# A change to a kernel

A Trainium2 kernel in Tile for eight cores. Each change is traced through the code before it is run; then its result is given, and at the end why.

## The inputs

From the reference program:

~~~python
kernel_name = 'mk_adj_resnorm_d2_adj_r2_a623fd'
_drawn_inputs = setup_float32
def setup_float32(seed: int=0):
    np.random.seed(seed)
    _w = jnp.asarray
    def _rec_inputs():
        import jax
        import jax.numpy as jnp
        _gk = jax.random.key(0)
        x = -0.000929 + 1 * jax.random.normal(jax.random.fold_in(_gk, 1), (8192, 64), jnp.float32)
        _a = jax.random.bernoulli(jax.random.fold_in(_gk, 2), 0.000488281, (8192, 8192))
        _a = jnp.logical_or(_a, jnp.swapaxes(_a, -1, -2))
        _a = jnp.logical_or(_a, jnp.eye(8192, dtype=bool))
        _af = _a.astype(jnp.float32)
        adj = _af
        return (x, adj)
    x, adj = _rec_inputs()
    def _L0_gnn_setup():
        import jax, jax.numpy as jnp
        import numpy as np
        N, D_IN, D_OUT = (8192, 64, 64)
        AVG_DEG = 32.0
        L2_EPS = 1e-12
        key = jax.random.key(0)
        kx, ka, kw, kb = jax.random.split(key, 4)
        X = jax.random.normal(kx, (N, D_IN), dtype=jnp.float32)
        adj = (jax.random.uniform(ka, (N, N)) < AVG_DEG / N).astype(jnp.float32)
        bound = 1.0 / np.sqrt(2 * D_IN)
        W = jax.random.uniform(kw, (2 * D_IN, D_OUT), dtype=jnp.float32, minval=-bound, maxval=bound)
        b = jax.random.uniform(kb, (D_OUT,), dtype=jnp.float32, minval=-bound, maxval=bound)
        return {'X': X, 'adj': adj, 'W': W, 'b': b}
    _L0_gnn_all = _L0_gnn_setup()
    _L0_gnn_in = {k: v for k, v in _L0_gnn_all.items() if k in ('W', 'b')}
    del _L0_gnn_all
    def _L1_gnn_setup():
        import jax, jax.numpy as jnp
        import numpy as np
        N = 8192
        F = 64
        O = 64
        key = jax.random.key(0)
        k1, k2, k3 = jax.random.split(key, 3)
        features = jax.random.normal(k1, (N, F), dtype=jnp.float32)
        adj = jax.random.uniform(k2, (N, N), dtype=jnp.float32)
        W = jax.random.normal(k3, (O, 2 * F), dtype=jnp.float32)
        return {'features': features, 'adj': adj, 'W': W}
    _L1_gnn_all = _L1_gnn_setup()
    _L1_gnn_in = {k: v for k, v in _L1_gnn_all.items() if k in ('W',)}
    del _L1_gnn_all
    return {'x': x, 'adj': adj, 'L0_gnn_W': _L0_gnn_in['W'], 'L0_gnn_b': _L0_gnn_in['b'], 'L1_gnn_W': _L1_gnn_in['W']}
def setup_float32(seed=0):
    import zlib
    import numpy as np
    out = dict(_drawn_inputs(seed))
    spreads = {}
    factors = {'L0_gnn_b': 2.874}
    for name, (base, spread) in spreads.items():
        noise = np.random.default_rng([zlib.crc32(name.encode()), seed]).standard_normal(out[name].shape)
        drawn = base * np.exp(spread * noise) if base else spread * noise
        out[name] = jnp.asarray(drawn.astype(out[name].dtype))
    for name, factor in factors.items():
        out[name] = (out[name] * factor).astype(out[name].dtype)
    return out
def setup_inputs():
    return {k: jnp.asarray(v).astype(jnp.bfloat16) for k, v in setup_float32(0).items()}
~~~

## The kernel

This version passes the check below.

~~~python
from concourse import mybir, masks
import concourse.bass as bass
from concourse.libnrt import PhysicalAddress, get_dma_mask_from_physical, logical_to_physical_core_id
def input_shard_spec():
    return {"adj": (("core_a", "core_b", "hbm"), None), "x": (("core_a", "core_b", "hbm"), None)}
def kernel(tc, ins, outs):
    nc = tc.nc
    bf, f32 = mybir.dt.bfloat16, mybir.dt.float32
    OP = mybir.AluOpType
    AF = mybir.ActivationFunctionType
    x, adj, W0, b0, W1 = (ins[k] for k in ("x", "adj", "L0_gnn_W", "L0_gnn_b", "L1_gnn_W"))
    out = outs[0]
    GROUPS = [list(range(8))]
    NB = 32
    adj_r = adj[:, :].rearrange("(hr g i l) (a c) -> hr l g a i c", hr=2, g=4, i=32, l=4, a=4)
    adj_v = adj[:, :].rearrange("(hr gp g i l) (a s h c) -> hr l h gp a i g s c", hr=2, gp=2, g=2, i=32, l=4, a=4, s=2, h=2)
    x_v = x[:, :].rearrange("(h p l) f -> p h (l f)", h=2, p=128)
    out_v = out[:, :].rearrange("(c h p l) f -> h p c (l f)", c=8, h=2, p=128)
    ENG = {mybir.EngineType.DVE, mybir.EngineType.PE, mybir.EngineType.Activation, mybir.EngineType.Pool, mybir.EngineType.SP}
    with (
        tc.tile_pool(name="const", bufs=1) as cp,
        tc.tile_pool(name="ld", bufs=5) as lp,
        tc.tile_pool(name="adjT", bufs=1) as ap_,
        tc.tile_pool(name="work", bufs=3) as wp,
        tc.tile_pool(name="pset", bufs=1, space=bass.MemoryType.PSUM) as pset,
        tc.tile_pool(name="pacc", bufs=2, space=bass.MemoryType.PSUM) as pacc,
        tc.tile_pool(name="pm", bufs=2, space=bass.MemoryType.PSUM) as pm,
    ):
        xo = cp.tile([128, 8, 64], bf, name="xo")
        w0s = cp.tile([64, 2, 64], bf, name="w0s")
        w1r = cp.tile([64, 128], bf, name="w1r")
        bias = cp.tile([128, 64], bf, name="bias")
        nc.sync.dma_start(out=xo[:].rearrange("p (h l) f -> p h (l f)", h=2), in_=x_v)
        nc.scalar.dma_start(out=w0s[:], in_=W0[:, :].rearrange("(t k) n -> k t n", t=2))
        eps = cp.tile([128, 1], f32, name="eps")
        warm = cp.tile([128, 1], f32, name="warm")
        nc.vector.memset(eps[:], 1e-5)
        nc.scalar.activation(out=warm[:], in_=eps[:], func=AF.Sqrt)
        nc.scalar.dma_start(out=bias[:], in_=b0[None, :].to_broadcast([128, 64]))
        nc.scalar.dma_start(out=w1r[:], in_=W1[:, :])
        yall = [cp.tile([128, 8, 64], bf, name=f"ya{k}") for k in range(8)]
        xw = cp.tile([128, 8, 8, 65], bf, name="xw")
        og = [cp.tile([128, 8, 256], bf, name=f"og{h}") for h in range(2)]
        xwo = cp.tile([128, 8, 65], bf, name="xwo")
        z0 = cp.tile([128, 8, 64], f32, name="z0")
        d2 = cp.tile([128, 8], f32, name="d2")
        e2 = cp.tile([128, 8], f32, name="e2")
        identb = cp.tile([128, 128], bf, name="identb")
        identf = cp.tile([128, 128], f32, name="identf")
        zero = cp.tile([128, 128], bf, name="zero")
        w1c = cp.tile([64, 2, 64], f32, name="w1c")
        ob = [cp.tile([128, 4, 64], bf, name=f"ob{h}") for h in range(2)]
        ms_cm = tc.manual_schedule(engines=ENG)
        ms_cm.__enter__()
        masks.make_identity(nc, identb[:])
        masks.make_identity(nc, identf[:])
        cc_cm = tc.collective(replica_groups=GROUPS, shared_outs=[y[:] for y in yall] + [xw[:], og[0][:], og[1][:]], sems=11)
        cc = cc_cm.__enter__()
        nc.gpsimd.memset(xwo[:, :, 64:65], 1.0)
        nc.vector.memset(zero[:], 0.0)
        xto_p = pset.tile([64, 8, 128], bf, name="xto_p", tag="s0")
        xto = cp.tile([64, 8, 128], bf, name="xto")
        for k in range(8):
            nc.tensor.transpose(out=xto_p[:, k, :], in_=xo[:, k, :], identity=identb[:])
        nc.scalar.copy(out=xto[:, 0:4, :], in_=xto_p[:, 0:4, :])
        nc.vector.tensor_copy(out=xto[:, 4:8, :], in_=xto_p[:, 4:8, :])
        zo_p = [pset.tile([128, 8, 64], f32, name=f"zo_p{t}", tag=f"s{1 + t}") for t in range(2)]
        for t in range(2):
            for k in range(8):
                nc.tensor.matmul(out=zo_p[t][:, k, :], lhsT=xto[:, k, :], rhs=w0s[:, 1 - t, :], start=True, stop=True)
        nc.scalar.copy(out=xwo[:, 0:4, 0:64], in_=zo_p[0][:, 0:4, :])
        nc.vector.tensor_copy(out=xwo[:, 4:8, 0:64], in_=zo_p[0][:, 4:8, :])
        inc = cc.remote_dma_broadcast_einops(
            xw[:].rearrange("p e k f -> p (e k f)"), xwo[:].rearrange("p k f -> p (k f)"), remote_sem=cc.sems[8],
            repeat="R (m e) f -> S (R m) (e f)", sizes={"e": 8},
        )
        cc.wait_inc(cc.sems[8], inc, acquire=[xw[:]])
        def setup2():
            nc.vector.tensor_tensor(
                out=z0[:], in0=zo_p[1][:], in1=bias[:].unsqueeze(1).to_broadcast([128, 8, 64]), op=OP.add
            )
            wcen = cp.tile([64, 2, 64], f32, name="wcen")
            st, mv = cp.tile([64, 2, 6], f32, name="wst"), cp.tile([64, 2, 2], f32, name="wmv")
            w1p = pm.tile([64, 2, 64], f32, name="w1p", tag="m")
            nc.vector.tensor_copy(out=wcen[:, 0, :], in_=w1r[:, 64:128])
            nc.vector.tensor_tensor(out=wcen[:, 1, :], in0=w1r[:, 0:64], in1=identf[0:64, 0:64], op=OP.add)
            for t in range(2):
                nc.vector.bn_stats(out=st[:, t, :], in_=wcen[:, t, :])
            for t in range(2):
                nc.vector.bn_aggr(out=mv[:, t, :], in_=st[:, t, :])
            for t in range(2):
                nc.vector.tensor_scalar(out=wcen[:, t, :], in0=wcen[:, t, :], scalar1=mv[:, t, 0:1], scalar2=None, op0=OP.subtract)
            for t in range(2):
                nc.tensor.transpose(out=w1p[:, t, :], in_=wcen[:, t, :], identity=identf[0:64, 0:64])
            nc.scalar.copy(out=w1c[:], in_=w1p[:])
            for j in range(4):
                acc2.append(pset.tile([128, 512], f32, name=f"acc2{j}", tag=f"s{j}"))
                nc.tensor.matmul(out=acc2[j][:, 0:128], lhsT=zero[:], rhs=zero[:], start=True, stop=False, skip_group_check=True)
        acc2 = []
        def a2(rb):
            return acc2[rb // 2][:, 64 * (rb % 2):64 * (rb % 2) + 64]
        adjT = [ap_.tile([128, NB, 128], f32, name=f"aT{k}") for k in range(8)]
        aTb = [
            t[:].rearrange("p t i -> p (t i)").bitcast(bf).rearrange("p (t i two) -> p t i two", t=NB, two=2) for t in adjT
        ]
        st8 = [dict() for _ in range(8)]
        def wt(rb, name, shape, dt=f32):
            st8[rb][name] = wp.tile(shape, dt, name=name)
            return st8[rb][name]
        def load_t(rb, j):
            A = lp.tile([128, 2, 2, 256], f32, name="A")
            if rb < 7 or j < 2:
                nc.sync.dma_start(out=A[:].rearrange("p g s c -> p (g s c)").bitcast(bf), in_=adj_r[rb // 4, rb % 4, j])
            else:
                for g in range(2):
                    for c in range(2):
                        nc.sync.dma_start(out=A[:, g, c].bitcast(bf), in_=adj_v[rb // 4, rb % 4, j - 2, 1][:, :, g, c])
            st8[rb][j] = A
        def tr(rb, j, half):
            A = st8[rb][j]
            if rb < 7 or j < 2:
                nc.vector.transpose(
                    out=adjT[rb][:, 16 * half:16 * half + 16, 32 * j:32 * j + 32].rearrange("p t (s m) -> p t s m", s=2),
                    in_=A[:].rearrange("p s h (m t) -> h p t s m", t=16)[half],
                )
            else:
                t0 = 16 * (j - 2) + 8 * half
                nc.vector.transpose(
                    out=adjT[rb][:, t0:t0 + 8, 64:128].rearrange("p t (g i) -> p t g i", g=2),
                    in_=A[:].rearrange("p g s (m t) -> p t g (s m)", t=16)[:, 8 * half:8 * half + 8],
                )
        def cols(rb, k, e):
            return aTb[rb][:, 16 * (k // 4) + 2 * e + k % 4 // 2, :, k % 2]
        def l1(rb, h, lo=0, hi=8):
            if (h, lo) == (0, 0):
                st8[rb]["acc"] = pacc.tile([128, 65], f32, name="acc")
                nc.tensor.matmul(out=st8[rb]["acc"][:], lhsT=identb[:], rhs=xwo[:, rb, :], start=True, stop=False)
            acc = st8[rb]["acc"]
            for e in range(lo, hi):
                for k in range(4 * h, 4 * h + 4):
                    nc.tensor.matmul(
                        out=acc[:], lhsT=cols(rb, k, e), rhs=xw[:, e, k, :], start=False, stop=(k == 7 and e == 7)
                    )
        def ln_a0(rb):
            d1 = wt(rb, "d1", [128, 1])
            nc.vector.tensor_scalar(out=d1[:], in0=st8[rb]["acc"][:, 64:65], scalar1=1.0, scalar2=None, op0=OP.max)
        def ln_a(rb, fast):
            acc, d1 = st8[rb]["acc"], st8[rb]["d1"]
            z, zr = wt(rb, "z", [128, 64]), wt(rb, "zr", [128, 64])
            sq, ss, rn = wt(rb, "sq", [128, 64]), wt(rb, "ss", [128, 1]), wt(rb, "rn", [128, 1])
            nc.vector.scalar_tensor_tensor(out=z[:], in0=z0[:, rb, :], scalar=d1[:], in1=acc[:, 0:64], op0=OP.mult, op1=OP.add)
            nc.scalar.activation(out=zr[:], in_=z[:], func=AF.Relu)
            if fast:
                nc.vector.scalar_tensor_tensor(out=sq[:], in0=z[:], scalar=0.0, in1=z[:], op0=OP.max, op1=OP.mult, accum_out=ss[:])
            else:
                nc.scalar.activation(out=sq[:], in_=zr[:], func=AF.Square, accum_out=ss[:])
            nc.scalar.activation(out=rn[:], in_=ss[:], func=AF.Sqrt)
            nc.scalar.copy(out=d2[:, rb:rb + 1], in_=acc[:, 64:65])
            nc.gpsimd.tensor_scalar(out=e2[:, rb:rb + 1], in0=d2[:, rb:rb + 1], scalar1=d2[:, rb:rb + 1], scalar2=1e-5, op0=OP.mult, op1=OP.mult)
        def ln_n(rb):
            n = wt(rb, "n", [128, 1])
            nc.vector.scalar_tensor_tensor(
                out=n[:], in0=st8[rb]["d1"][:], scalar=1e-12, in1=st8[rb]["rn"][:], op0=OP.mult, op1=OP.max
            )
        def ln_b(rb):
            s = st8[rb]
            u, n, e1 = wt(rb, "u", [128, 64]), s["n"], wt(rb, "e1", [128, 1])
            nc.vector.scalar_tensor_tensor(out=u[:], in0=xo[:, rb, :], scalar=n[:], in1=s["zr"][:], op0=OP.mult, op1=OP.add)
            nc.vector.tensor_scalar(out=e1[:], in0=n[:], scalar1=n[:], scalar2=1e-5, op0=OP.mult, op1=OP.mult)
        def ln_c(rb):
            s = st8[rb]
            st, rs = wt(rb, "st", [128, 6]), wt(rb, "rs", [128, 1])
            nc.vector.bn_stats(out=st[:], in_=s["u"][:].unsqueeze(2).to_broadcast([128, 64, 2]))
            nc.scalar.activation(out=rs[:], in_=st[:, 2:3], func=AF.Sqrt, scale=1.0 / 64, bias=s["e1"][:])
        def ln_d(rb):
            nc.vector.reciprocal(out=st8[rb]["rs"][:], in_=st8[rb]["rs"][:])
        def pe_t(rb):
            ut_p = pm.tile([64, 128], f32, name="ut_p", tag="m")
            nc.tensor.transpose(out=ut_p[:], in_=st8[rb]["u"][:], identity=identf[:])
            st8[rb]["ut_p"] = ut_p
        def act_ut(rb):
            ut, ut_p = wt(rb, "ut", [64, 128]), st8[rb]["ut_p"]
            nc.scalar.copy(out=ut[:], in_=ut_p[:])
        def pe_y(rb):
            y_p = pm.tile([128, 64], f32, name="y_p", tag="m")
            nc.tensor.matmul(out=y_p[:], lhsT=st8[rb]["ut"][:], rhs=w1c[:, 0, :], start=True, stop=True)
            st8[rb]["y_p"] = y_p
        def send_y(rb):
            y_p = st8[rb]["y_p"]
            ymine = wt(rb, "ymine", [128, 64], bf)
            nc.scalar.activation(out=ymine[:], in_=y_p[:], func=AF.Copy, scale=st8[rb]["rs"][:])
            ya = yall[rb]
            inc = cc.remote_dma_broadcast_einops(
                ya[:].rearrange("p e f -> p (e f)"), ymine[:], remote_sem=cc.sems[rb],
                repeat="R (m e) f -> S (R m) (e f)", sizes={"e": 8},
            )
            cc.wait_inc(cc.sems[rb], inc, acquire=[ya[:]])
        def pe_s0(rb):
            rd = wt(rb, "rd", [128, 1])
            nc.gpsimd.tensor_scalar(out=rd[:], in0=st8[rb]["rs"][:], scalar1=d2[:, rb:rb + 1], scalar2=None, op0=OP.mult)
        def pe_s1(rb):
            s_p = pm.tile([128, 64], f32, name="s_p", tag="m")
            nc.tensor.matmul(out=s_p[:], lhsT=st8[rb]["ut"][:], rhs=w1c[:, 1, :], start=True, stop=True)
            st8[rb]["s_p"] = s_p
        def act_own(rb):
            s_p = st8[rb]["s_p"]
            own = wt(rb, "own", [128, 64], bf)
            nc.scalar.activation(out=own[:], in_=s_p[:], func=AF.Copy, scale=st8[rb]["rd"][:])
        def pe_s2(rb):
            nc.tensor.matmul(out=a2(rb), lhsT=identb[:], rhs=st8[rb]["own"][:], start=False, stop=False, skip_group_check=True)
        def l2(k, rb):
            for e in range(8):
                nc.tensor.matmul(
                    out=a2(rb), lhsT=cols(rb, k, e), rhs=yall[k][:, e, :],
                    start=False, stop=(k == 7 and e == 7), skip_group_check=True,
                )
        for rb in range(8):
            for g in range(4):
                load_t(rb, g)
        pid = nc.sync.partition_id()
        def run(kq):
            for k, q in kq:
                l2(k, q)
        done = set()
        SLOW, FAST = (0, 1, 3, 3, 4, 5), (0, 1, 2, 2, 3, 4)
        STEPS = [[h + d for d in (SLOW if p < 4 else FAST)] for p, h in enumerate((13, 19, 27, 34, 43, 50, 58))]
        SENT = [st[5] // 2 for st in STEPS]
        SLOT = 46
        WAIT = 3
        def todo(s, wait):
            return [
                (k, q) for k in range(7) for q in range(8)
                if (k, q) not in done and s >= SENT[k] + wait and s >= 4 * q + (3 if q < 7 else 2 + k // 4)
            ]
        def pairs(r):
            done.update(r)
            run(r)
        def dve(step):
            for p in range(7):
                for j in range(6):
                    if step == STEPS[p][j]:
                        (ln_a0, lambda p: ln_a(p, p >= 4), ln_n, ln_b, ln_c, ln_d)[j](p)
                        if j == 3 and p < 6:
                            pe_t(p)
                        if j == 4 and p < 6:
                            act_ut(p)
        left = 0
        for s in range(31):
            t, j = divmod(s, 4)
            left = SLOT + min(0, left)
            for half in range(2):
                tr(t, j, half)
                dve(2 * s + half)
            if s == 2:
                setup2()
            for p in range(6):
                if s == SENT[p]:
                    pe_y(p)
                    send_y(p)
                    pe_s0(p)
                    pe_s1(p)
                    act_own(p)
                    left -= 18
            if t < 7 and j == 3:
                l1(t, 0)
                l1(t, 1)
                left -= 64
            if t == 7 and j == 2:
                l1(t, 0)
                left -= 32
            for p in range(6):
                if s == SENT[p] + 1:
                    pe_s2(p)
            r = todo(s, WAIT)[:max(0, left // 8)]
            left -= 8 * len(r)
            pairs(r)
        tr(7, 3, 0)
        dve(62)
        pe_t(6)
        act_ut(6)
        l1(7, 1, 0, 4)
        pe_y(6)
        send_y(6)
        pe_s0(6)
        tr(7, 3, 1)
        l1(7, 1, 4, 8)
        ln_a0(7)
        ln_a(7, True)
        r = todo(31, 0)
        r.sort(key=lambda kq: (kq[0] == 6, kq))
        pairs(r[:6])
        pe_s1(6)
        act_own(6)
        ln_n(7)
        ln_b(7)
        ln_c(7)
        ln_d(7)
        pe_s0(7)
        pairs(r[6:10])
        pe_t(7)
        act_ut(7)
        pairs(r[10:12])
        pe_y(7)
        send_y(7)
        pe_s1(7)
        act_own(7)
        pe_s2(6)
        pairs(r[12:])
        pe_s2(7)
        assert len(done) == 56
        run([(7, q) for q in range(8)])
        n2 = [dict() for _ in range(4)]
        def stat(j):
            s = n2[j]
            s["st"] = cp.tile([128, 2, 3], f32, name=f"st2{j}")
            s["rs"] = cp.tile([128, 2], f32, name=f"rs2{j}")
            s["nb"] = cp.tile([128, 2], f32, name=f"nb2{j}")
            nc.vector.bn_stats(
                out=s["st"][:].rearrange("p h c -> p (h c)"), in_=acc2[j][:, 0:128].rearrange("p (h f) -> p f h", h=2)
            )
            for h in range(2):
                nc.scalar.activation(
                    out=s["rs"][:, h:h + 1], in_=s["st"][:, h, 2:3], func=AF.Sqrt, scale=1.0 / 64,
                    bias=e2[:, 2 * j + h:2 * j + h + 1],
                )
        def norm(j):
            s = n2[j]
            nc.vector.reciprocal(out=s["rs"][:], in_=s["rs"][:])
            if j < 3:
                nc.vector.scalar_tensor_tensor(
                    out=s["nb"][:], in0=s["st"][:, :, 1], scalar=-1.0, in1=s["rs"][:], op0=OP.mult, op1=OP.mult
                )
            for h in range(2):
                o = ob[j // 2][:, 2 * (j % 2) + h, :]
                if h == 0 or j == 3:
                    nc.vector.tensor_scalar(
                        out=o, in0=a2(2 * j + h), scalar1=s["st"][:, h, 1:2], scalar2=s["rs"][:, h:h + 1],
                        op0=OP.subtract, op1=OP.mult,
                    )
                else:
                    nc.scalar.activation(
                        out=o, in_=a2(2 * j + h), func=AF.Identity, scale=s["rs"][:, h:h + 1], bias=s["nb"][:, h:h + 1]
                    )
        def send(h):
            for arm in tc.SwitchCoreId([mybir.EngineType.Pool], n=128):
                rank = arm.logical % 8
                dst = logical_to_physical_core_id(arm.logical - rank)
                to = PhysicalAddress.from_phys(dst)
                mask = get_dma_mask_from_physical(int(arm) % 128, dst)
                cc.remote_dma(
                    og[h][:, rank, :], ob[h][:].rearrange("p a f -> p (a f)"), remote_sem=cc.sems[9 + h],
                    pid=to.pnc, routing_id=to.rid, dma_engine_mask=mask,
                )
                if rank == 0:
                    total = sum(
                        bin(get_dma_mask_from_physical(logical_to_physical_core_id(arm.logical + r), dst)).count("1")
                        for r in range(8)
                    )
                    cc.wait_inc(cc.sems[9 + h], total, acquire=[og[h][:]])
        stat(0)
        stat(1)
        norm(0)
        stat(2)
        norm(1)
        send(0)
        stat(3)
        norm(2)
        norm(3)
        send(1)
        cc_cm.__exit__(None, None, None)
        ms_cm.__exit__(None, None, None)
        with tc.If(pid == 0):
            for h in range(2):
                nc.sync.dma_start(out=out_v[h], in_=og[h][:])
~~~

## The check

Each version is built for the chip and then run in the instruction-level simulator with its race detector on. The run must end, and the outputs must be finite and agree with the reference within bounds. A version can fail by a data race, a semaphore race, a deadlock, NaN or inf, wrong values, a read of memory that it has not written, or a refusal by the build. The simulator fills memory that was never written with NaN and refuses most reads of bytes that still belong to an earlier tile. Tile gives a tile its slot at its first write; tiles of one tag take their slots in the order in which the code first writes them, while other ready work may be reordered; a deadlock over slots is found when the kernel is built.

## Change 1, to the kernel above

~~~diff
--- before.py
+++ after.py
@@ -157,16 +157,12 @@
             nc.scalar.activation(out=rn[:], in_=ss[:], func=AF.Sqrt)
             nc.scalar.copy(out=d2[:, rb:rb + 1], in_=acc[:, 64:65])
             nc.gpsimd.tensor_scalar(out=e2[:, rb:rb + 1], in0=d2[:, rb:rb + 1], scalar1=d2[:, rb:rb + 1], scalar2=1e-5, op0=OP.mult, op1=OP.mult)
-        def ln_n(rb):
-            n = wt(rb, "n", [128, 1])
-            nc.vector.scalar_tensor_tensor(
-                out=n[:], in0=st8[rb]["d1"][:], scalar=1e-12, in1=st8[rb]["rn"][:], op0=OP.mult, op1=OP.max
-            )
-        def ln_b(rb):
+        def ln_b(rb, eng):
             s = st8[rb]
-            u, n, e1 = wt(rb, "u", [128, 64]), s["n"], wt(rb, "e1", [128, 1])
-            nc.vector.scalar_tensor_tensor(out=u[:], in0=xo[:, rb, :], scalar=n[:], in1=s["zr"][:], op0=OP.mult, op1=OP.add)
-            nc.vector.tensor_scalar(out=e1[:], in0=n[:], scalar1=n[:], scalar2=1e-5, op0=OP.mult, op1=OP.mult)
+            n, u, e1 = wt(rb, "n", [128, 1]), wt(rb, "u", [128, 64]), wt(rb, "e1", [128, 1])
+            eng.scalar_tensor_tensor(out=n[:], in0=s["d1"][:], scalar=1e-12, in1=s["rn"][:], op0=OP.mult, op1=OP.max)
+            eng.scalar_tensor_tensor(out=u[:], in0=xo[:, rb, :], scalar=n[:], in1=s["zr"][:], op0=OP.mult, op1=OP.add)
+            eng.tensor_scalar(out=e1[:], in0=n[:], scalar1=n[:], scalar2=1e-5, op0=OP.mult, op1=OP.mult)
         def ln_c(rb):
             s = st8[rb]
             st, rs = wt(rb, "st", [128, 6]), wt(rb, "rs", [128, 1])
@@ -222,9 +218,10 @@
             for k, q in kq:
                 l2(k, q)
         done = set()
-        SLOW, FAST = (0, 1, 3, 3, 4, 5), (0, 1, 2, 2, 3, 4)
-        STEPS = [[h + d for d in (SLOW if p < 4 else FAST)] for p, h in enumerate((13, 19, 27, 34, 43, 50, 58))]
-        SENT = [st[5] // 2 for st in STEPS]
+        STEPS = [
+            (h, h + 1, h + 1, h + 5 - (p >= 4), h + 6 - (p >= 4)) for p, h in enumerate((13, 19, 27, 35, 43, 51, 58))
+        ]
+        SENT = [st[4] // 2 for st in STEPS]
         SLOT = 46
         WAIT = 3
         def todo(s, wait):
@@ -237,12 +234,11 @@
             run(r)
         def dve(step):
             for p in range(7):
-                for j in range(6):
+                for j in range(5):
                     if step == STEPS[p][j]:
-                        (ln_a0, lambda p: ln_a(p, p >= 4), ln_n, ln_b, ln_c, ln_d)[j](p)
-                        if j == 3 and p < 6:
+                        (ln_a0, lambda p: ln_a(p, p >= 4), lambda p: ln_b(p, nc.gpsimd), ln_c, ln_d)[j](p)
+                        if j == 3:
                             pe_t(p)
-                        if j == 4 and p < 6:
                             act_ut(p)
         left = 0
         for s in range(31):
@@ -253,6 +249,9 @@
                 dve(2 * s + half)
             if s == 2:
                 setup2()
+            if t < 7 and j == 3:
+                l1(t, 0)
+                left -= 64
             for p in range(6):
                 if s == SENT[p]:
                     pe_y(p)
@@ -262,9 +261,7 @@
                     act_own(p)
                     left -= 18
             if t < 7 and j == 3:
-                l1(t, 0)
                 l1(t, 1)
-                left -= 64
             if t == 7 and j == 2:
                 l1(t, 0)
                 left -= 32
@@ -276,8 +273,6 @@
             pairs(r)
         tr(7, 3, 0)
         dve(62)
-        pe_t(6)
-        act_ut(6)
         l1(7, 1, 0, 4)
         pe_y(6)
         send_y(6)
@@ -291,8 +286,7 @@
         pairs(r[:6])
         pe_s1(6)
         act_own(6)
-        ln_n(7)
-        ln_b(7)
+        ln_b(7, nc.vector)
         ln_c(7)
         ln_d(7)
         pe_s0(7)
~~~

### Trace

1. The diff, in order.
   - `ln_n` is removed and folded into `ln_b(rb, eng)`, which writes `n`, `u` and `e1` on a chosen engine.
   - `SLOW`/`FAST` are replaced by five-entry `STEPS` tuples, with `SENT = st[4] // 2`. The fourth and seventh heads become 35 and 51 for p = 3 and p = 5 (34 and 50 before).
   - `dve` loops over five entries. `ln_b` goes to `nc.gpsimd`, and `pe_t`/`act_ut` (tag "m" in `pm`) follow `ln_c` for every p.
   - `l1(t, 0)` moves ahead of the send block (`pacc`), while `l1(t, 1)` stays behind it.
   - The explicit `pe_t(6)` and `act_ut(6)` are removed from the tail.
   - The tail calls `ln_b(7, nc.vector)` in place of `ln_n(7)` and `ln_b(7)`.

2. Operands of the new Pool instructions. `n` reads `d1` and `rn`; `u` reads `xo[:, rb, :]`, `n` and `zr`; `e1` reads `n`. All come from `cp` or `wp`, so all are in SBUF. The Trainium skill's GPSIMD page denies that engine PSUM, and no operand here is in PSUM. The shapes are [128,1] and [128,64], and they match. The Trainium skill does not say whether Pool takes a `scalar_tensor_tensor`, so a small build risk remains.

3. Does `u` on Pool read `n` stale? Both instructions keep partitions 0 to 127, so core k reads the 16 partitions it wrote. `n` is a Tile tile, and dependency semaphores are generated for it. `d1` is written on DVE at h, `rn` and `zr` on ACT at h+1 inside `ln_a`, and `ln_b` is traced after `ln_a` because j=2 follows j=1 in the same step. The writers therefore come first. For rb 7, `ln_a0(7)` and `ln_a(7, True)` precede `ln_b(7, nc.vector)`. This closes.

4. The `STEPS` values by hand, with `h + 5 - (p >= 4)` and `h + 6 - (p >= 4)`:
   - p=0: (13, 14, 14, 18, 19), SENT 9.
   - p=1: (19, 20, 20, 24, 25), SENT 12.
   - p=2: (27, 28, 28, 32, 33), SENT 16.
   - p=3: (35, 36, 36, 40, 41), SENT 20.
   - p=4: (43, 44, 44, 47, 48), SENT 24.
   - p=5: (51, 52, 52, 55, 56), SENT 28.
   - p=6: (58, 59, 59, 62, 63), SENT 31.

5. Is each send after its `ln_d`? For p=0, step 19 is half 1 of s=9, and `pe_y(0)` runs later in s=9. For p=3, step 41 is s=20. For p=4, step 48 is half 0 of s=24. For p=5, step 56 is s=28. In every one of these `send_y` reads `rs` after the reciprocal. `ut` is written at the step of `ln_c`, before the send.

6. Slots of `pacc`, two buffers. `l1(t, 0)` first writes `acc` at s=4t+3. `l1(2)` at s=11 reuses the slot of rb 0, last read at step 14 (s=7). `l1(3)` at s=15 follows rb 1's read at step 20 (s=10). `l1(5)` at s=23 follows rb 3's read at step 36 (s=18). `l1(6)` at s=27 follows step 44 (s=22). `l1(7)` at s=30 follows rb 5's read at step 52 (s=26). Each reader is earlier in the code, so no cycle arises. The split of `l1(t, 0)` and `l1(t, 1)` around a send puts only `y_p` and `s_p` matmuls between them, in other PSUM tiles, so the `start=True` there cannot clear the bits of `acc`.

7. Slots of tag "m", two buffers. For p=0 the order is `ut_p` at step 18, then `y_p` and `s_p` in s=9. `ut_p` is read by `act_ut` at once, `y_p` by `send_y`, and `s_p` by `act_own`. `s_p` takes the slot of `ut_p`, whose read precedes it. For p=6, `dve(62)` emits `pe_t(6)` and `act_ut(6)`; `pe_y(6)` in the tail finds `ut`. The removed explicit calls are therefore replaced.

8. Coverage of pairs. In the tail `todo(31, 0)` needs `31 >= SENT[k]`, and the largest is 31. For q=7 it needs 28+2+k//4, at most 31. All 56 pairs end in `done`, and the assertion holds. In the loop `WAIT` is 3 and every picked k was sent earlier, so its `wait_inc` is already in the code. Sends keep one semaphore per rb, so no count mixes.

9. Which steps are ever called? The loop `for s in range(31)` calls `dve(2 * s + half)` for 0 to 61. The tail then calls `dve(62)`. After `tr(7, 3, 1)` comes `l1(7, 1, 4, 8)`, with no `dve(63)`. `STEPS[6][4]` is 63. Is `ln_d(6)` called elsewhere? The only explicit call is `ln_d(7)`. Before the change p=6 had 58+4 = 62, inside `dve(62)`. So `nc.vector.reciprocal(out=st8[rb]["rs"][:], ...)` is never emitted for rb 6.

10. What follows from that. `dve(62)` emits `ln_c(6)`, so `rs` holds sqrt(var(u) + e1), which is written and finite. `send_y(6)` then scales `y_p` with `scale=st8[rb]["rs"][:]`, multiplying by the deviation where a division is meant. `pe_s0(6)` forms `rd` as rs times `d2`, wrong in the same way. Nothing is unwritten, so NaN does not appear, and Tile sees a regular ACT-write to ACT-read dependency.

11. Does the last normalisation cancel it? `u` is n·x + zr with x near unit spread, so its deviation is about n, the norm of the unnormalised relu output, which itself carries a degree near 9. The deviation is far from 1, and the error factor is its square. For a block-6 row the own term and block-6 neighbours are inflated against neighbours from other blocks. Rows elsewhere with a block-6 neighbour get one inflated addend. The final norm divides by a per-row scale only, so the direction of such rows changes. With about eight neighbours per row, most rows are touched.

12. Weighing. Order, slots and semaphores all hold. The one build doubt is the Pool form of `scalar_tensor_tensor`, which nothing shown forbids. The omission of `ln_d(6)` is certain on every schedule and gives finite numbers. The forecast is wrong values.

Verdict before the run: it gives wrong values (chance of passing: 3 in 100).

### Result

The version was refused by the build.

~~~text
ValueError: I-398: Engine Pool is invalid for TensorScalarPtr instruction. Must be DVE. A scalar_tensor_tensor runs only on the Vector engine (DVE), and the compiler refuses the program. Use nc.vector.scalar_tensor_tensor
~~~

## Trying a fix

The message refuses a `scalar_tensor_tensor` on Pool: that form runs only on DVE. The change set `lambda p: ln_b(p, nc.gpsimd)` in `dve`, so both `eng.scalar_tensor_tensor` lines of `ln_b`, for `n` and for `u`, go to Pool for row blocks 0 to 6. Both have to be rewritten in forms that Pool takes; `tensor_scalar` is one, since `e2` and `rd` passed with it. Moving them back to DVE would undo the change. `n` fits one `tensor_scalar`; `u` has a second full tensor, so it needs a multiply and then a `tensor_tensor` add. Block 7 runs on `nc.vector` and may keep its fused `u`. The refusal also hid the fault of steps 9 and 10: `ln_d(6)` sits at step 63, which is never called, and must precede `send_y(6)`.

~~~diff
--- before.py
+++ after.py
@@ -161,6 +161,10 @@
             s = st8[rb]
             n, u, e1 = wt(rb, "n", [128, 1]), wt(rb, "u", [128, 64]), wt(rb, "e1", [128, 1])
-            eng.scalar_tensor_tensor(out=n[:], in0=s["d1"][:], scalar=1e-12, in1=s["rn"][:], op0=OP.mult, op1=OP.max)
-            eng.scalar_tensor_tensor(out=u[:], in0=xo[:, rb, :], scalar=n[:], in1=s["zr"][:], op0=OP.mult, op1=OP.add)
+            eng.tensor_scalar(out=n[:], in0=s["d1"][:], scalar1=1e-12, scalar2=s["rn"][:], op0=OP.mult, op1=OP.max)
+            if rb == 7:
+                eng.scalar_tensor_tensor(out=u[:], in0=xo[:, rb, :], scalar=n[:], in1=s["zr"][:], op0=OP.mult, op1=OP.add)
+            else:
+                eng.tensor_scalar(out=u[:], in0=xo[:, rb, :], scalar1=n[:], scalar2=None, op0=OP.mult)
+                eng.tensor_tensor(out=u[:], in0=u[:], in1=s["zr"][:], op=OP.add)
             eng.tensor_scalar(out=e1[:], in0=n[:], scalar1=n[:], scalar2=1e-5, op0=OP.mult, op1=OP.mult)
         def ln_c(rb):
@@ -274,4 +278,5 @@
         tr(7, 3, 0)
         dve(62)
+        ln_d(6)
         l1(7, 1, 0, 4)
         pe_y(6)
~~~

Pool now gets only `tensor_scalar` and `tensor_tensor`, all operands in SBUF on partitions 0 to 127, and computes the same `n` and `u`. `ln_d(6)` follows `ln_c(6)` in `dve(62)` and precedes `send_y(6)` and `pe_s0(6)`, so the missing reciprocal is back exactly once. No tile or semaphore is added. The remaining risk is small: the build may dislike an immediate `scalar1` beside a pointer `scalar2`, a mix printed only the other way round. Chance of passing: 90 in 100.

The patched version passed the check.

The run confirms that the build takes Pool's `tensor_scalar` and `tensor_tensor` here and that the values agree; it does not test `ln_d(6)` alone, nor a chip. The patch cures the fault, at one more Pool instruction for each of blocks 0 to 6. "Pool now gets only" is false: `nc.gpsimd.memset` stays. Returning `n` and `u` to `nc.vector` would undo only part, as `e1` could stay on Pool. A `dve(63)` before `pe_y(6)` would serve too.

## Why change 1 failed

The rule comes from the message: the operation itself is bound to DVE, wherever its operands lie. The first kernel was protected because `n` and `u` were written on `nc.vector`, with Pool given only `tensor_scalar` in this part. The second rule is that a step table is only as good as the steps called: each entry needs a call before its result is used. There `FAST` ended in 4, so the last entry for p=6 was 62, the last step called.

On a chip. The build refuses this version, so no program exists and nothing reaches a chip.

The trace in hindsight. Step 2 went wrong. It tested memory and shapes and left the operation itself as a "small build risk". Step 12 then ranked it low because "nothing shown forbids" it, so silence was taken for permission. The printed code gave a warning: the passing kernel uses Pool for `tensor_scalar` but writes each `scalar_tensor_tensor` on `nc.vector`. That is a hint, not proof.

Step 12 also put a later fault first; a refusal by the build precedes any value.

The second fault, found in steps 9 and 10, follows from the code, though no run showed it alone.

Step 1 names the "fourth and seventh heads"; the changed heads are the fourth and sixth, for p = 3 and p = 5.

Step 6 says that the split of `l1(t, 0)` and `l1(t, 1)` puts `y_p` and `s_p` matmuls between them. It puts nothing there: the split calls run at s = 3, 7, 11, 15, 19, 23 and 27, and the sends of the loop at s = 9, 12, 16, 20, 24 and 28. Its conclusion about `acc` stands.

To carry over. When a change moves a vector operation to Pool, check that the engine takes that very operation, apart from operand memory: here `tensor_scalar` is accepted on Pool and `scalar_tensor_tensor` is refused.
